# A change to a kernel

A Trainium2 kernel in raw Bass. Each change is traced through the code before it is run; then its result is given, and at the end why.

## The inputs

From the reference program:

~~~python
kernel_name = 'mk_gnn_resnorm_d2_gnn_r8_cd8d7b'
~~~

The reference program's inputs, by name, type and shape:

~~~text
x: float32 [1250, 1024]
src: int32 [40000]
dst: int32 [40000]
edge_type_2: int32 [40000]
L0_gnn_ln_weight: float32 [1024]
L0_gnn_W_rel: float32 [2, 1024, 286]
L0_gnn_W_root: float32 [1024, 286]
L0_gnn_conv_bias: float32 [286]
L0_gnn_wo_weight: float32 [286, 1024]
L1_gnn_ln_in_g: float32 [1024]
L1_gnn_ln_in_b: float32 [1024]
L1_gnn_W1: float32 [1024, 512]
L1_gnn_b1: float32 [512]
L1_gnn_W2: float32 [512, 256]
L1_gnn_b2: float32 [256]
L1_gnn_layer_Wa: float32 [3, 256, 256]
L1_gnn_layer_ba: float32 [3, 256]
L1_gnn_layer_Wb: float32 [3, 256, 256]
L1_gnn_layer_bb: float32 [3, 256]
L1_gnn_layer_ng: float32 [3, 256]
L1_gnn_layer_nb: float32 [3, 256]
L1_gnn_Wd1: float32 [256, 512]
L1_gnn_bd1: float32 [512]
L1_gnn_Wd2: float32 [512, 1024]
L1_gnn_bd2: float32 [1024]
L1_gnn_out_g: float32 [1024]
L1_gnn_out_b: float32 [1024]
~~~

## The kernel

This version passes the check below. Parts that the changes do not touch are left out, as marked.

~~~python
from contextlib import ExitStack
import concourse.bass as bass
from concourse import mybir
ALU = mybir.AluOpType
ACT = mybir.ActivationFunctionType
AX = mybir.AxisListType
F32 = mybir.dt.float32
F32R = mybir.dt.float32r
F16 = mybir.dt.float16
BF16 = mybir.dt.bfloat16
I32 = mybir.dt.int32
N, D, E = 1250, 1024, 40000
P = 125
T = N // P
PM = P // 16 * 16
KD = D // 128
R, F = 2, 286
FW = 3 * F
FH = FW // 2
# ... lines 20 to 25 stand in the diff
LOW = 128
G = E // (P * J)
GP = G + 4
W = 11
NW = -(-N // W)
C = T * W
ND = N + 24
H1, HB, L = 512, 256, 3
K1, K2 = H1 // 128, HB // 128
SPAN = 16
ROUND = 1.5 * 2 ** 18
UG = KD + 1
PIECES = ((0, 1), (1, 2), (2, 4), (4, 6), (6, 8))
C0, CS = 374, 300
CH = [(0, 250), (250, 500), (750, 500)]
LAG = 3
CUT = 416
EPS0, EPS = 1e-6, 1e-5
def graph_kernel(nc, x, src, dst, typ, ln_w, w_rel, w_root, conv_b, wo, g_in, b_in, w1, b1, w2, b2,
                 wa, ba, wb, bb, ng, nb, wd1, bd1, wd2, bd2, g_out, b_out, out):
    with ExitStack() as ctx:
        top = [16512]
        def at(off, name, shape, dt):
            return nc.alloc_sbuf_tensor_at(name, shape, dt, offset=off)
# ... lines 50 to 60 left out
        (adj, ident, eps0, epsc, xt, bign, rs0, zero, rc), base = stack(top[0], [
            ("adj", [P, R, T, ND], F32R), ("ident", [128, 128], F32), ("eps0", [P, 1], F32),
            ("epsc", [P, 1], F32), ("xt", [P, D], F32), ("bign", [1, 2], I32), ("rs0", [P, 1], F32), ("zero", [P, 1], F32), ("rc", [P, 2, 2], F32)])
        y_base = base
        (y_hi, y_lo, y_root), base = stack(base, [
            ("y_hi", [P, T, YH], F32R), ("y_lo", [P, T, 2 * F], F32R), ("y_root", [P, T, F], F32)])
        lo_base = y_base + size([P, T, YH], F32R)
        y_f = at(lo_base, "y_f", [P, T, 2 * F], F32)
        (junk1,), end = stack(lo_base + 8 * 4 * 2 * F, [("junk1", [P, D], F32)])
        assert end <= base - size([P, T, F], F32)
        (src_i, dst_i, typ_i, e_code, e_mark, bounds, lnw8, iota_r), end = stack(base - size([P, T, F], F32), [
            (n, [G, J * P], d) for n, d in (("src_i", I32), ("dst_i", I32), ("typ_i", I32), ("e_code", F32), ("e_mark", F32))] + [
            ("bounds", [G, 2 * H], F32), ("lnw8", [KD, 128], F32), ("iota_r", [128, 128], F32)])
        assert end <= base
        (e_low, e_blk, gaps, ends), end = stack(lo_base + 4 * 4 * 2 * F, [
            ("e_low", [G, J * P], F32), ("e_blk", [G, J * P], F32), ("gaps", [1, 480], F32), ("ends", [1, 2, H * G], F32)])
        assert end <= lo_base + 8 * 4 * 2 * F
        p1 = base
        (w_all, xn, xnT, oh_low, oh_code, iota_c, iota_l, iota_i, edge, farC, codeF, lnw,
         mini, miniF, small1, signs), end1 = stack(p1, [
             ("w_all", [128, KD, FW], F32), ("xn", [P, D], F32), ("xnT", [128, KD, P], F32),
             ("oh_low", [P, 2, H, LOW, JH], BF16), ("oh_code", [P, 2, H, R * C, JH], BF16),
             ("iota_c", [P, R * C, JH], F16), ("iota_l", [P, LOW, JH], F16), ("iota_i", [128, 1], F32),
             ("edge", [P, 2, GP, J], F16), ("farC", [P, GP, J], F32),
             ("codeF", [P, GP, J], F16), ("lnw", [128, KD], F32),
             ("mini", [1, GP * H], I32), ("miniF", [1, GP * H], F32), ("small1", [P, 8], F32), ("signs", [1, 8], F32)])
# ... lines 87 to 93 stand in the diff
        def x_of(v):
            return (xt, xn)[v]
        def x1(t):
            return x1_first[:, t] if t < 6 else x1_rest[:, t - 6] if t < 9 else xt[:]
        adj1 = top[0] + size([P, T, ND], F32)
        adj1_end = top[0] + size([P, R, T, ND], F32)
        (w1_s, w2_s, xh, hT, r1T), end3 = stack(adj1, [
            ("w1_s", [128, KD, H1], F32), ("w2_s", [128, K1, HB], F32), ("xh", [P, 2, D], F32),
            ("hT", [128, KD, 2 * P], F32), ("r1T", [128, K1, 2 * P], F32)])
        (rT, wd1_s, wd2_s, nb_b, wb_s), end = stack(adj1, [
            ("rT", [128, K2, N], F32), ("wd1_s", [128, K2, H1], F32), ("wd2_s", [128, K1, D], F32),
            ("nb_b", [P, L, HB], F32), ("wb_s", [128, K2, HB], F32)])
        z_base = max(end, end3)
        (zT,), end = stack(z_base, [("zT", [128, K2, N], F32)])
        assert end <= adj1_end, (end, adj1_end)
        adj_x = at(top[0], "adj_x", [P, R, T, ND], F32)
        (dT, h3T, x_bo, s5, ot), end5 = stack(top[0], [
            ("dT", [128, K1, 2 * P], F32), ("h3T", [128, K2, 2 * P], F32), ("x_bo", [P, 2, D], F32),
            ("s5", [P, 2, D], F32), ("ot", [P, 2, D], F32)])
        assert end5 <= adj1
        (h, wa_s, h_hi, h_lo, zt, st4, small4, mv4, mv5, sd5, rs5, tl), end4 = stack(y_base, [
            ("h", [P, T, HB], F32), ("wa_s", [128, K2, HB], F32), ("h_hi", [P, T, HB], F32R),
            ("h_lo", [P, T, HB], F32R), ("zt", [P, 5, HB], F32),
# ... lines 117 to 119 left out
        (w5, junk), end = stack(y_base + size([P, T, HB], F32) + size([128, K2, HB], F32) + size([128, K1, 2 * P], F32), [
            ("w5", [P, 2, D], F32), ("junk", [P, D], F32)])
# ... lines 122 to 125 left out
        wo_base = root_base + size([P, 9, D], F32)
        (bd2_b, go_b, bo_b, bb_b, ng_b), end5b = stack(wo_base, [
            ("bd2_b", [P, D], F32), ("go_b", [P, D], F32), ("bo_b", [P, D], F32),
            ("bb_b", [P, L, HB], F32), ("ng_b", [P, L, HB], F32)])
        assert end5b <= wo_base + size([P, 3, D], F32) + size([P, F], F32) + size([P, 5, F], F32)
        pb = ctx.enter_context(nc.psum_tensor("banks", [128, 8, 512], F32))
# ... lines 132 to 137 left out
        def spread(a):
            return a.rearrange("(o d) -> o d", o=1).broadcast_to([P, a.shape[0]])
        x_t, out_t = tiled(x), tiled(out)
        lnw_in, consts_in, x_in = sem("lnw_in"), sem("consts_in"), sem("x_in")
# ... lines 142 to 149 left out
        wo_in, w2_in, wab_in, wd_in, rows_in, fin_in = (sem("wo_in"), sem("w2_in"), sem("wab_in"),
# ... lines 151 to 164 left out
        agg_mm, root_b, cnt_max, cnt_rcp, rel0_added, pre_elu, neg_part, elu_parts, elu_done = (
            sem(n) for n in ("agg_mm", "root_b", "cnt_max", "cnt_rcp", "rel0_added", "pre_elu",
                             "neg_part", "elu_parts", "elu_done"))
        adj_sum, adj_self, yT_ps, yT_copied, wo_mm, res_done, res_stats, res_mv = (
            sem(n) for n in ("adj_sum", "adj_self", "yT_ps", "yT_copied", "wo_mm", "res_done",
# ... lines 170 to 173 left out
        xh_ready, xhT_ps, hT_lo, hT_hi, r1_mm, r1_done, h_mm, h_done = (
            sem(n) for n in ("xh_ready", "xhT_ps", "hT_lo", "hT_hi", "r1_mm", "r1_done", "h_mm",
                             "h_done"))
# ... lines 177 to 201 left out
        def load_w(eng, q):
            ks = slice(*PIECES[q])
            part = slice(ks.start * 128, ks.stop * 128)
            eng.dma_start(w_all[:, ks, 0:F], w_root[part].rearrange("(k p) f -> p k f", p=128)).then_inc(w_in[q], 16)
            for r in range(R):
                eng.dma_start(w_all[:, ks, (r + 1) * F:(r + 2) * F],
                              w_rel[r, part].rearrange("(k p) f -> p k f", p=128)).then_inc(w_in[q], 16)
        def zeros(n):
            return zero[:, 0:1].rearrange("p (a b) -> p a b", a=1).broadcast_to([P, T, n])
        @block.sync
        def _(sp):
            def load_x(t, v):
                for rows in row_parts:
                    sp.dma_start(x_of(v)[rows], x_t[t][rows]).then_inc(xs_in[v], 16)
            load_x(0, 0)
            sp.dma_start(lnw8[:], ln_w.rearrange("(k p) -> k p", p=128)).then_inc(lnw_in, 16)
            for q in range(len(PIECES)):
                load_w(sp, q)
            load_x(1, 1)
            with sp.Fori(0, T // 2 - 1) as i:
                for v in range(2):
                    sp.wait_ge(xnT_ps, i * 4 + 2 * v + 2)
                    sp.wait_ge(xn_sq, i * 2 + v + 1)
                    for rows in row_parts:
                        sp.dma_start(x_of(v)[rows], x_t[bass.ds(i * 2 + v + 2, 1), rows].rearrange("o p d -> (o p) d")).then_inc(xs_in[v], 16)
            sp.wait_ge(xnT_ps, 2 * T - 2)
            sp.wait_ge(xn_sq, T - 1)
            for rows in row_parts:
                sp.dma_start(xt[rows], x_t[0][rows]).then_inc(x_in, 16)
            sp.wait_ge(adj_done, 1)
# ... lines 232 to 240 stand in the diff
                for rows in row_parts:
                    sp.dma_start(xt[rows], x_t[t][rows]).then_inc(x_in, 16)
            for t in range(1, T - 1):
                next_x(t)
                if t <= len(vectors):
                    a, d = vectors[t - 1]
                    with nc.allow_non_contiguous_dma(reason="vectors onto the partitions, 4 bytes each"):
                        sp.dma_start(a[:], column(d)).then_inc(consts_in, 16)
            sp.dma_start(b2_b[:], spread(b2)).then_inc(consts_in, 16)
            sp.wait_ge(agg_mm, T)
            sp.wait_ge(adj_sum, T)
            for f in range(K1):
                cols = slice(f * 128, (f + 1) * 128)
                sp.dma_start(w1_s[:, :, cols], w1[:, cols].rearrange("(k p) f -> p k f", p=128)).then_inc(w1_in[f], 16)
                if f == 1:
                    next_x(T - 1)
            sp.dma_start(w2_s[:], w2.rearrange("(k p) f -> p k f", p=128)).then_inc(w2_in, 16)
            def weights_of(i):
                sp.dma_start(wb_s[:], wb[i].rearrange("(k p) f -> p k f", p=128)).then_inc(wab_in, 16)
                with nc.allow_non_contiguous_dma(reason="a vector onto the partitions, 4 bytes each"):
                    sp.dma_start(ba_c[:], column(ba[i])).then_inc(wab_in, 16)
            def spread_rows(a, d):
                sp.dma_start(a[:], d.rearrange("l d -> (l d)").rearrange("(o d) -> o d", o=1)
# ... lines 264 to 270 stand in the diff
            spread_rows(ng_b, ng)
            sp.wait_ge(h_mm, 1 + T)
            weights_of(0)
            spread_rows(nb_b, nb)
            sp.dma_start(wd1_s[:], wd1.rearrange("(k p) f -> p k f", p=128)).then_inc(wd_in, 16)
            sp.dma_start(wd2_s[:], wd2.rearrange("(k p) f -> p k f", p=128)).then_inc(wd_in, 16)
            for i in range(1, L):
                sp.wait_ge(wb_mm, T * i)
                sp.dma_start(wa_s[:], wa[i].rearrange("(k p) f -> p k f", p=128)).then_inc(wab_in, 16)
                weights_of(i)
            for t in range(T - 1):
                sp.wait_ge(f_done, t + 1)
                for rows in row_parts:
                    sp.dma_start(out_t[t][rows], ot[rows, t % 2]).then_inc(out_done[t % 2], 16)
            sp.wait_ge(f_done, T)
            rows, rest = row_parts
            sp.dma_start(out_t[T - 1][rows, CUT:D], ot[rows, (T - 1) % 2, CUT:D]).then_inc(out_done[(T - 1) % 2], 16)
            sp.wait_ge(half_done, 1)
            sp.dma_start(out_t[T - 1][rest], ot[rest, (T - 1) % 2]).then_inc(out_done[(T - 1) % 2], 16)
            for u in range(2):
                sp.wait_ge(out_done[u], 32 * T // 2)
            sp.wait_ge(out_half, 16)
        @block.gpsimd
        def _(pool):
# ... lines 295 to 301 left out
            for c0 in (0, YH - 2):
                pool.tensor_scalar(y_hi[:, :, c0:c0 + 2], zero[:, 0:1].rearrange("p (a b) -> p a b", a=1).broadcast_to([P, T, 2]),
                                   1.0, None, ALU.add).then_inc(ones_set, 1)
            for t in range(T):
                pool.wait_ge(y_copied, 1 + t + 1)
                pool.tensor_tensor(y_lo[:, t], y_f[:, t], y_hi[:, t, 2:2 + 2 * F], ALU.subtract).then_inc(y_split, 1)
            def second_norm(t):
# ... lines 309 to 311 left out
                pool.tensor_scalar(xh[:, t % 2], x1(t), small2[:, 2, t:t + 1], small2[:, 3, t:t + 1],
# ... lines 313 to 316 left out
            def with_bd2(t):
                pool.wait_ge(xh_ready, t + 1)
                pool.tensor_tensor(x1(t), x1(t), bd2_b[:], ALU.add).then_inc(xb_done, 1)
# ... lines 320 to 332 left out
            with pool.Fori(1, L) as i:
# ... lines 334 to 338 left out
            for t in range(T):
                if t >= 2:
                    pool.wait_ge(o_res, t - 1)
                pool.tensor_tensor(x_bo[:, t % 2], x1(t), bo_b[:], ALU.add).then_inc(xo_done, 1)
        @block.scalar
        def _(act):
# ... lines 345 to 351 left out
            def root_of(t, v):
                act.wait_ge(xn_sq, t + 1)
                act.activation(small1[:, 2 + v:3 + v], small1[:, v:v + 1], ACT.Sqrt, bias=eps0[:, 0:1],
                               scale=1.0 / D).then_inc(xn_sd, 1)
# ... lines 356 to 361 left out
            def evacuate(t, v):
# ... lines 363 to 367 left out
                act.activation(root, pb[0:P, 2 + 2 * v, 0:F], ACT.Copy, scale=rstd)
                act.activation(hi[:, 2:2 + FA], pb[0:P, 2 + 2 * v, F:FH], ACT.Copy, scale=rstd)
                act.activation(hi[:, 2 + FA:2 + 2 * F], pb[0:P, 3 + 2 * v, 0:FH], ACT.Copy, scale=rstd)
                whole = y_f[:, bass.ds(t, 1)].rearrange("p o f -> p (o f)")
                act.activation(whole[:, 0:FA], pb[0:P, 2 + 2 * v, F:FH], ACT.Copy, scale=rstd)
                act.activation(whole[:, FA:2 * F], pb[0:P, 3 + 2 * v, 0:FH], ACT.Copy, scale=rstd).then_inc(y_copied, 1)
            def tile_of_1(t, v, uses, last, cleared=None):
# ... lines 375 to 377 left out
                if not last:
# ... lines 379 to 394 left out
            act.copy(lnw[:], pb[:, 4, 480:480 + KD]).then_inc(lnw_set, 1)
            act.wait_ge(lnw_set, 1)
            act.wait_ge(xnT_ps, 1)
            weigh(0)
            act.wait_ge(xnT_ps, 2)
            weigh(1)
            squares(0, 0)
            root_of(0, 0)
            act.wait_ge(small_set, 3)
            filled(0, slice(0, C0), C0).then_inc(adj_zero, 1)
            act.wait_ge(codes_ready, 1)
            act.copy(farC[:, 0:G], pb[0:P, 1, 0:J * G].rearrange("p (j g) -> p g j", j=J)).then_inc(far_copied, 1)
            act.wait_ge(xnT_ps, 3)
            act.wait_ge(proj_mm, 1 + 1)
            weigh(0)
            squares(1, 1)
            root_of(1, 1)
            evacuate(0, 0)
            with act.Fori(0, T // 2 - 2) as i:
                tile_of_1(i * 2 + 1, 1, i * 32 + 64, False, i * CS + C0)
                tile_of_1(i * 2 + 2, 0, i * 32 + 64, False, i * CS + C0)
            for t in (T - 3, T - 2):
                tile_of_1(t, t % 2, 32 * ((t + 1) // 2) + 32, False)
            tile_of_1(T - 1, 1, None, True)
            def elu_parts_of(t):
# ... lines 420 to 430 stand in the diff
            def first_norm(t):
                act.wait_ge(ln1_shift, t + 1)
                act.activation(x1(t), x1(t), ACT.Identity, scale=small2[:, 0, t:t + 1],
                               bias=small2[:, 1, t:t + 1]).then_inc(x1_ready, 1)
            def second_sd(t):
                act.wait_ge(x1_mv, t + 1)
                act.activation(small2[:, 2, t:t + 1], mv[:, t, 3:4], ACT.Sqrt, bias=epsc[:, 0:1]).then_inc(ln2_sd, 1)
            def weigh_first(c):
                act.wait_ge(r1_mm, 1 + c * K1)
                act.wait_ge(xhT_ps, c * 4 + 1)
                for i in range(4):
# ... lines 442 to 453 stand in the diff
                turned(t - 1)
                if t > 1:
                    first_norm(t - 2)
                elu_parts_of(t)
                if t < T - 1:
                    if t > 1:
# ... lines 460 to 472 stand in the diff
            relus_of_3(0, [1])
            second_sd(T - 1)
            relus_of_3(0, range(2, K1))
            def high_part(t, made):
                act.wait_ge(h_done, 1 + made)
                act.copy(h_hi[:, t], h[:, t]).then_inc(hi_done, 1)
            for c in range(1, T // 2):
                weigh_first(c)
                for t in (2 * c - 2, 2 * c - 1):
                    high_part(t, t + 1)
                relus_of_3(c, range(K1))
            for t in (T - 2, T - 1):
                high_part(t, t + 1)
            def z_copies(i):
                for c, (c0, n) in enumerate(CH):
                    act.wait_ge(z_mm, i * 3 + c + 1)
                    act.copy(zT[:, 0, c0:c0 + n], pb[:, c, 0:n]).then_inc(z_lo, 1)
            def relus_of_a(i, c):
                c0, n = CH[c]
                for f in range(K2 if c == 2 else 1):
                    act.wait_ge(wa_mm, i * 6 + 2 * c + f + 1)
                    act.activation(rT[:, f, c0:c0 + n], pb[:, 3 * f + c, 0:n], ACT.Relu,
                                   bias=ba_c[:, f:f + 1]).then_inc(r_lo, 1)
# ... lines 496 to 499 left out
            with act.Fori(0, L - 1) as i:
# ... lines 501 to 511 left out
            def copies(c):
                act.wait_ge(h3T_ps, c + 1)
                act.wait_ge(d1_mm, 1 + c * K1)
                act.copy(h3T[:].rearrange("p k (u n) -> p u k n", u=2),
                         pb[:, 0 if c < 2 else 6, 0:4 * P].rearrange("p (u k n) -> p u k n", u=2, k=K2)).then_inc(h3T_done, 1)
            def relus(c, blocks):
                for f in blocks:
# ... lines 519 to 523 left out
            def deviation(t, m, mean, squares, done):
# ... lines 525 to 529 left out
                act.activation(sd5[:, u, m:m + 1], sd5[:, u, m + 1:m + 2], ACT.Sqrt, bias=epsc[:, 0:1],
                               scale=1.0 / D).then_inc(done, 1)
# ... lines 532 to 549 left out
            copies(0)
# ... lines 551 to 554 left out
            copies(1)
# ... lines 556 to 561 left out
            copies(2)
# ... lines 563 to 566 left out
            for c in range(1, T // 2):
# ... lines 568 to 575 left out
                if c + 2 < T // 2:
                    copies(c + 2)
# ... lines 578 to 584 left out
            act.activation(junk[:, 512:D], s5[:, u, 512:D], ACT.Square, bias=tl[:, 3:4], accum_out=tl[:, 5:6]).then_inc(f_sq, 1)
            act.wait_ge(f_sq, T)
            act.wait_ge(half_bias, 2)
            act.activation(sd5[:, u, 2:3], tl[:, 5:6], ACT.Sqrt, bias=tl[:, 6:7], scale=1.0 / D).then_inc(f_sd, 1)
# ... lines 589 to 593 left out
            rows = row_parts[0]
            act.dma_start(out_t[t][rows, 0:CUT], ot[rows, u, 0:CUT]).then_inc(out_half, 16)
        @block.tensor
        def _(pe):
            for s in (proj_mm, wo_mm, r1_mm, h_mm, d1_mm, d2_mm,):
                pe.sem_inc(s, 1)
            def turn_edges(f, a):
                for j in range(J):
                    ins = pe.transpose(pb[0:P, f, j * G:(j + 1) * G], a[:, j * P:(j + 1) * P], ident[0:G, 0:G])
# ... lines 603 to 609 left out
            def turn(q, v):
                for i in range(4):
                    k = 4 * q + i
                    ins = pe.transpose(pb[:, 6 + q, i * P:(i + 1) * P], x_of(v)[:, k * 128:(k + 1) * 128], ident[0:P, 0:P])
# ... lines 614 to 620 left out
            def tile_of_1(t, v, g0, odd, rows, uses):
# ... lines 622 to 625 left out
                extra = rows - KD
# ... lines 627 to 649 left out
            pe.transpose(pb[:, 4, 480:480 + KD], lnw8[:], ident[0:KD, 0:KD]).then_inc(lnw_ps, 1)
# ... lines 651 to 654 left out
            for u in range(KD):
# ... lines 656 to 659 left out
                for q, ks in enumerate(PIECES):
                    if u == ks[0]:
                        pe.wait_ge(w_in[q], 48)
                if u == 2:
                    pe.wait_ge(bounds_ready, 1)
                    for i in range(2 * H):
                        ins = pe.transpose(pb[0:1, 4 + i // H, i % H * G:(i % H + 1) * G], bounds[:, i:i + 1], ident[0:G, 0:G])
                    ins.then_inc(bounds_ps, 1)
                if u == 4:
                    pe.wait_ge(lows_ready, 1)
                    turn_edges(0, e_low)
                if u == 5:
                    pe.wait_ge(edges_ready, 1)
                    turn_edges(1, e_code).then_inc(edges_ps, 1)
                if u == KD - 1:
                    pe.wait_ge(xs_in[1], 32)
                    turn(0, 1)
                products(u, 0)
            pe.wait_ge(codes_ready, 1)
            pe.wait_ge(far_copied, 1)
            with pe.Fori(0, T // 2 - 1) as i:
                tile_of_1(i * 2 + 1, 1, i * (2 * UG), 0, UG, i * 32 + 64)
                tile_of_1(i * 2 + 2, 0, i * (2 * UG) + UG, UG % 2, UG, i * 32 + 64)
# ... lines 683 to 708 stand in the diff
                            k = 4 * q + i
# ... lines 710 to 716 stand in the diff
                for f in range(K1):
                    if f == 1:
                        pe.wait_ge(res_done, T)
                    if f >= 2:
# ... lines 721 to 727 stand in the diff
                    turn_chunk(c + 1)
                pe.wait_ge(r1_done, 1 + c * K1 + K1)
                pe.wait_ge(w2_in, 16)
                pe.wait_ge(h_done, 1 + c * 2)
                for u in range(2):
                    for k in range(K1):
                        ins = pe.matmul(pb[0:P, 6 + u, 0:HB], r1T[:, k, u * P:(u + 1) * P], w2_s[:, k],
                                        start=(k == 0), stop=(k == K1 - 1))
                    ins.then_inc(h_mm, 1)
            def relations(kind, a):
                for t in range(T):
                    if t >= 2:
                        pe.wait_ge(pre_elu, t - 1)
                    b = 2 * (t % 2)
                    for s in range(T):
                        if t > 0 and s == (T - 2 if t == 1 else T // 2):
                            turn_elu(t - 1)
                        if s == T - 1 and t == 0:
                            pe.wait_ge(y_split, 2 + T)
                        for r in range(R):
                            w0 = 2 * (1 - r)
                            mine = a[:, r, s, t * P:(t + 1) * P]
                            pe.matmul(pb[0:P, b + r, 0:F + 2], mine, y_hi[:, s, r * (F + 2):(r + 1) * (F + 2)].bitcast(kind),
                                      start=(s == 0), stop=False)
                            ins = pe.matmul(pb[0:P, b + r, w0:w0 + F], mine, y_lo[:, s, r * F:(r + 1) * F].bitcast(kind),
# ... lines 753 to 759 stand in the diff
            pe.wait_ge(y_split, 1 + T)
            with pe.If(big > 0):
                with pe.Fori(0, NW * G) as i:
                    pe.wait_ge(s_onehots, i + 1)
                    count(0).then_inc(s_counts_mm, 1)
                pe.wait_ge(adj_done, 1)
                relations(F32, adj_x)
            with pe.Else():
# ... lines 768 to 777 stand in the diff
                if s < T - 1:
                    return [(False, c, f, part) for f in range(K2) for part in (h_hi, h_lo)
                            for c in range(len(CH))]
                return [(True, c, f, part) for c in range(len(CH)) for f in range(K2)
                        for part in (h_hi, h_lo)]
            def aggregate(s):
                with pe.If(big > 0):
                    for c, (c0, n) in enumerate(CH):
                        for f in range(K2):
                            ins = pe.matmul(pb[:, 3 * f + c, 0:n], h[:, s, f * 128:(f + 1) * 128],
                                            adj_x[:, 0, s, c0:c0 + n], start=(s == 0), stop=(s == T - 1))
                        if s == T - 1:
                            ins.then_inc(z_mm, 1)
                with pe.Else():
                    for s_last, c, f, part in passes(s):
                        c0, n = CH[c]
                        ins = pe.matmul(pb[:, 3 * f + c, 0:n], part[:, s, f * 128:(f + 1) * 128],
                                        adj[:, 0, s, c0:c0 + n], start=(s == 0 and part is h_hi),
                                        stop=(s_last and part is h_lo))
                        if s_last and f == K2 - 1 and part is h_lo:
                            ins.then_inc(z_mm, 1)
            def first(i, c):
                c0, n = CH[c]
# ... lines 801 to 836 left out
            with pe.Fori(0, L - 1) as i:
                layer(i)
            def turn_h(c):
# ... lines 840 to 850 left out
                for u in range(2):
                    for k in range(K2):
                        ins = pe.transpose(pb[:, 0 if c < 2 else 6, (2 * u + k) * P:(2 * u + k + 1) * P],
                                           h[:, 2 * c + u, k * 128:(k + 1) * 128], ident[0:P, 0:P])
# ... lines 855 to 907 left out
            for c in range(1, T // 2):
                last = c + 1 == T // 2
                decode_2(c, 0, 0)
                if not last:
# ... lines 912 to 914 left out
                if not last:
# ... lines 916 to 922 left out
        def _(dve):
# ... lines 924 to 930 left out
            dve.tensor_scalar(ident[:], iota_r[:], iota_i[:, 0:1], None, ALU.is_equal).then_inc(small_set, 1)
            dve.tensor_copy(iota_l[:], iota_r[0:P].rearrange("p (n o) -> p n o", o=1).broadcast_to([P, LOW, JH]))
# ... lines 933 to 988 left out
            def spread_out(a, g, n):
                return a[:, bass.ds(g, 1)].rearrange("p o (q j) -> p (o q) j", q=H).rearrange(
                    "p q (o j) -> p q o j", o=1).broadcast_to([P, H, n, JH])
            def both(a, n):
                return a[:].rearrange("p (o n) j -> p o n j", o=1).broadcast_to([P, H, n, JH])
# ... lines 994 to 1011 left out
            def tile_of_1(t, v, g0, odd, rows, placed):
                base = bases(g0)
                for u in range(rows):
# ... lines 1015 to 1022 left out
                    more = rows == UG or u + 2 < rows
# ... lines 1024 to 1029 left out
                    if u + 1 < rows:
                        base = bases(g + 1)
            def counted(placed):
                with dve.Fori(0, T // 2 - 1) as i:
# ... lines 1034 to 1037 left out
            def far_counted():
# ... lines 1039 to 1041 left out
                dve.tensor_scalar(farC[:], farC[:], float(W), None, ALU.add).then_inc(far_ready, 1)
                dve.tensor_scalar(miniF[:], mini[:], -float(W), None, ALU.add).then_inc(far_ready, 1)
                dve.wait_ge(far_ready, 2)
                with dve.Fori(1, NW + 1) as w:
                    dve.tensor_scalar(farC[:], farC[:], -float(W), None, ALU.add).then_inc(s_codes, 1)
                    dve.tensor_scalar(miniF[:], miniF[:], float(W), float(N), ALU.add, ALU.min).then_inc(s_codes, 1)
                    dve.wait_ge(s_codes, w * 4 - 2)
                    dve.tensor_copy(codeF[:], farC[:]).then_inc(s_codes, 1)
                    dve.tensor_copy(mini[:], miniF[:]).then_inc(s_codes, 1)
                    with dve.Fori(0, G) as g:
                        dve.wait_ge(s_codes, w * 4)
                        lows(g, 0)
                        codes(g, 0, codeF).then_inc(s_onehots, 1)
                        dve.wait_ge(s_counts_mm, w * G - G + g + 1)
                        base = bases(g)
                        for q in range(H):
                            cols = adj_x[:, :, :, bass.ds(base[q], W)]
                            dve.tensor_tensor(cols, cols, window(0, q), ALU.add).then_inc(s_added, 1)
                            dve.wait_ge(s_added, (w * G - G + g) * H + q + 1)
            def after_counts():
                dve.memset(small1[:, 7:8], 0.0).then_inc(adj_done, 1)
                dve.wait_ge(cb_in, 16)
                dve.wait_ge(y_copied, 1 + T)
# ... lines 1065 to 1072 stand in the diff
                counts = pb[0:P, 2 * b:2 * b + 2].rearrange("p r c -> p (r c)")[:, 0:512 + F + 1:512 + F]
                dve.tensor_scalar(rc[:, 0], counts, 1.0, None, ALU.max).then_inc(cnt_max, 1)
                dve.wait_ge(cnt_max, t + 1)
                dve.reciprocal(rc[:, 1], rc[:, 0]).then_inc(cnt_rcp, 1)
                dve.wait_ge(cnt_rcp, t + 1)
                dve.wait_ge(root_b, t + 1)
                dve.scalar_tensor_tensor(sums, pb[0:P, 2 * b, 2:F + 2], rc[:, 1, 0:1], sums, ALU.mult, ALU.add).then_inc(rel0_added, 1)
                dve.wait_ge(rel0_added, t + 1)
                dve.scalar_tensor_tensor(sums, pb[0:P, 2 * b + 1, 0:F], rc[:, 1, 1:2], sums, ALU.mult, ALU.add).then_inc(pre_elu, 1)
                dve.wait_ge(pre_elu, t + 1)
                dve.tensor_scalar(below, sums, 0.0, None, ALU.min).then_inc(neg_part, 1)
                cols = slice(t * P, (t + 1) * P)
                dve.tensor_tensor(adj[:, 0, :, cols], adj[:, 0, :, cols], adj[:, 1, :, cols], ALU.add).then_inc(adj_sum, 1)
                dve.wait_ge(elu_parts, t + 1)
# ... lines 1087 to 1100 stand in the diff
                dve.bn_stats(st2[:, 1], x1(t)[:, 512:D]).then_inc(res_stats, 1)
                dve.wait_ge(res_stats, t + 1)
                dve.bn_aggr(mv[:, t, 0:2], st2[:].rearrange("p a b -> p (a b)")).then_inc(res_mv, 1)
                dve.wait_ge(res_mv, t + 1)
            def shift(t, m, r, sd, rstd, done):
                dve.wait_ge(sd, t + 1)
                dve.reciprocal(small2[:, r, t:t + 1], small2[:, r, t:t + 1]).then_inc(rstd, 1)
                dve.wait_ge(rstd, t + 1)
                dve.scalar_tensor_tensor(small2[:, r + 1, t:t + 1], mv[:, t, m:m + 1], -1.0, small2[:, r, t:t + 1],
                                         ALU.mult, ALU.mult).then_inc(done, 1)
            def first_shift(t):
                shift(t, 0, 0, ln1_sd, ln1_rstd, ln1_shift)
            def second_stats(t):
                dve.wait_ge(x1_ready, t + 1)
                dve.bn_stats(st2[:, 0], x1(t)[:, 0:512])
                dve.bn_stats(st2[:, 1], x1(t)[:, 512:D]).then_inc(x1_stats, 1)
                dve.wait_ge(x1_stats, t + 1)
                dve.bn_aggr(mv[:, t, 2:4], st2[:].rearrange("p a b -> p (a b)")).then_inc(x1_mv, 1)
                dve.wait_ge(x1_mv, t + 1)
            def second_shift(t):
                shift(t, 2, 2, ln2_sd, ln2_rstd, ln2_shift)
            def weigh_turned(c):
                dve.wait_ge(r1_mm, 1 + c * K1)
                for u, q in ((0, 1), (1, 0), (1, 1)):
                    dve.wait_ge(xhT_ps, c * 4 + 2 * u + q + 1)
                    for i in range(4):
                        k = 4 * q + i
                        ins = dve.tensor_scalar(hT[:, k, u * P:(u + 1) * P], pb[:, 2 * u + q, i * P:(i + 1) * P],
# ... lines 1129 to 1135 left out
            def aggregated(adj):
                for t in range(T):
                    relations(t, t % 2, adj)
                    last = t == T - 1
                    if t > 1 and not last:
# ... lines 1141 to 1143 left out
                    if t > 1 and not last:
                        second_shift(t - 2)
                    if t > 0 and not last:
# ... lines 1147 to 1179 left out
            with dve.Fori(1, T // 2 - 1) as c:
# ... lines 1181 to 1185 left out
            def layer(i, last):
# ... lines 1187 to 1217 left out
                for t in range(T):
                    if t + 1 < T and not (last and t == 1):
                        stats(t + 1)
                    update(t)
                    if last and t == 1:
                        stats(t + 1)
            with dve.Fori(0, L - 1) as i:
                layer(i, False)
            layer(L - 1, True)
            def decoded(t):
# ... lines 1228 to 1232 left out
                dve.scalar_tensor_tensor(s5[:, u], pb[0:P, 2 + 2 * u:4 + 2 * u].rearrange("p a b -> p (a b)"), 1.0,
                                         x1(t), ALU.mult, ALU.add, accum_out=mv5[:, u, 0:1]).then_inc(o_sum, 1)
                dve.wait_ge(o_sum, t + 1)
                dve.tensor_scalar(mv5[:, u, 1:2], mv5[:, u, 0:1], -1.0 / D, None, ALU.mult).then_inc(o_mv, 1)
# ... lines 1237 to 1242 left out
            def weighed(t):
# ... lines 1244 to 1254 left out
                dve.tensor_scalar(mv5[:, u, 3:4], mv5[:, u, 2:3], -1.0 / D, None, ALU.mult).then_inc(f_mv, 1)
            def half_sum(t, q, total):
                u = t % 2
                part = slice(q * 512, (q + 1) * 512)
                return dve.scalar_tensor_tensor(s5[:, u, part], pb[0:P, 2 + 2 * u + q], 1.0, x1(t)[:, part], ALU.mult, ALU.add,
# ... lines 1260 to 1280 left out
            dve.tensor_scalar(mv5[:, u, 1:2], mv5[:, u, 0:1], tl[:, 0:1], -1.0 / D, ALU.add, ALU.mult).then_inc(o_mv, 1)
# ... lines 1282 to 1293 left out
            dve.tensor_scalar(mv5[:, u, 3:4], tl[:, 1:2], tl[:, 2:3], -1.0 / D, ALU.add, ALU.mult).then_inc(f_mv, 1)
# ... lines 1295 to 1301 left out
            dve.scalar_tensor_tensor(tl[:, 6:7], tl[:, 4:5], 1.0 / D, tl[:, 6:7], ALU.mult, ALU.subtract).then_inc(half_bias, 1)
# ... lines 1303 to 1305 left out
            dve.tensor_scalar(ot[:, u, CUT:D], s5[:, u, CUT:D], rs5[:, u, 1:2], rs5[:, u, 2:3], ALU.mult,
# ... lines 1307 to 1312 left out
def kernel(**inputs):
# ... lines 1314 to 1323 left out
    out = nc.dram_tensor("out_x", (N, D), F32, kind="ExternalOutput").ap()
# ... lines 1325 to 1327 left out
~~~

## The check

Each version is built for the chip and then run in the instruction-level simulator with its race detector on. The run must end, and the outputs must be finite and agree with the reference within bounds. A version can fail by a data race, a semaphore race, a deadlock, NaN or inf, wrong values, a read of memory that it has not written, or a refusal by the build. The simulator fills memory that was never written with NaN and refuses most reads of bytes that still belong to an earlier tile.

## Change 1, to the kernel above

~~~diff
--- before.py
+++ after.py
@@ -20,6 +20,7 @@
 FA = F // 2
 YH = 2 * F + 4
 FB = [128, 128, F - 256]
+Q, QW = 4, D // 4
 J = 4
 H = 2
 JH = J // H
@@ -87,7 +88,7 @@
         root_base = p1 - size([P, T, F], F32)
         (x1_rest, x1_first, wo_s, cb_b, ybuf, yT, tails, mv, small2, st2, b2_b, g_c, b_c, b1_c, ba_c, bd1_c), end2 = stack(root_base, [
             ("x1_rest", [P, 3, D], F32), ("x1_first", [P, 6, D], F32), ("wo_s", [128, 3, D], F32), ("cb_b", [P, F], F32),
-            ("ybuf", [P, 5, F], F32), ("yT", [128, 3, P], F32), ("tails", [P, 64], F32), ("mv", [P, T, 4], F32),
+            ("ybuf", [P, 5, F], F32), ("yT", [128, 3, P], F32), ("tails", [P, 32 * Q], F32), ("mv", [P, T, 4], F32),
             ("small2", [P, 4, T + 2], F32), ("st2", [P, 2, 6], F32),
             ("b2_b", [P, HB], F32), ("g_c", [128, KD], F32), ("b_c", [128, KD], F32),
             ("b1_c", [128, K1], F32), ("ba_c", [128, K2], F32), ("bd1_c", [128, K1], F32)])
@@ -232,9 +233,9 @@
             sp.wait_ge(proj_mm, 1 + 2 * T)
             sp.dma_start(cb_b[:], spread(conv_b)).then_inc(cb_in, 16)
             sp.dma_start(wo_s[:, 0:2, :], wo[0:256].rearrange("(k p) d -> p k d", p=128)).then_inc(wo_in, 16)
-            for q in range(2):
-                sp.dma_start(wo_s[32 * q:32 * q + FB[2], 2, q * 512:(q + 1) * 512],
-                             wo[256:F, q * 512:(q + 1) * 512]).then_inc(wo_in, 16)
+            for q in range(Q):
+                sp.dma_start(wo_s[32 * q:32 * q + FB[2], 2, q * QW:(q + 1) * QW],
+                             wo[256:F, q * QW:(q + 1) * QW]).then_inc(wo_in, 16)
             vectors = ((g_c, g_in), (b_c, b_in), (b1_c, b1), (bd1_c, bd1))
             def next_x(t):
                 sp.wait_ge(res_done, t)
@@ -264,7 +265,7 @@
                              .broadcast_to([P, L * HB]).rearrange("p (l d) -> p l d", l=L)).then_inc(rows_in, 16)
             sp.wait_ge(rel0_added, T)
             sp.dma_start(wa_s[:], wa[0].rearrange("(k p) f -> p k f", p=128)).then_inc(wab_in, 16)
-            sp.wait_ge(wo_mm, 1 + 2 * T)
+            sp.wait_ge(wo_mm, 1 + Q * T)
             for a, d in ((bd2_b, bd2), (go_b, g_out), (bo_b, b_out)):
                 sp.dma_start(a[:], spread(d)).then_inc(fin_in, 16)
             spread_rows(bb_b, bb)
@@ -420,11 +421,11 @@
                 act.wait_ge(neg_part, t + 1)
                 act.activation(ybuf[:, 2], ybuf[:, 1], ACT.Exp)
                 act.activation(ybuf[:, 3], ybuf[:, 0], ACT.Relu).then_inc(elu_parts, 1)
-            def turned(t):
+            def turned(t, b=4):
                 act.wait_ge(yT_ps, t + 1)
-                act.wait_ge(wo_mm, 1 + 2 * t)
-                act.copy(yT[:, 0:2].rearrange("p k n -> p (k n)"), pb[:, 4, 0:2 * P])
-                act.copy(yT[0:64, 2], pb[0:64, 4, 2 * P:3 * P]).then_inc(yT_copied, 1)
+                act.wait_ge(wo_mm, 1 + Q * t)
+                act.copy(yT[:, 0:2].rearrange("p k n -> p (k n)"), pb[:, b, 0:2 * P])
+                act.copy(yT[:, 2], pb[:, b + 1, 0:P]).then_inc(yT_copied, 1)
             def first_sd(t):
                 act.wait_ge(res_mv, t + 1)
                 act.activation(small2[:, 0, t:t + 1], mv[:, t, 1:2], ACT.Sqrt, bias=epsc[:, 0:1]).then_inc(ln1_sd, 1)
@@ -442,12 +443,12 @@
                     ins = act.activation(hT[:, i, 0:P], pb[:, 0, i * P:(i + 1) * P], ACT.Identity,
                                          scale=g_c[:, i:i + 1], bias=b_c[:, i:i + 1])
                 ins.then_inc(hT_lo, 1)
-            def relus_of_3(c, blocks):
+            def relus_of_3(c, blocks, b0=4):
                 for f in blocks:
                     if f == 0:
                         act.wait_ge(h_mm, 1 + c * 2)
                     act.wait_ge(r1_mm, 1 + c * K1 + f + 1)
-                    act.activation(r1T[:, f], pb[:, 4 + f % 2, 0:2 * P],
+                    act.activation(r1T[:, f], pb[:, b0 if f == 0 else 4 + f % 2, 0:2 * P],
                                    ACT.Relu, bias=b1_c[:, f:f + 1]).then_inc(r1_done, 1)
             elu_parts_of(0)
             for t in range(1, T):
@@ -460,13 +461,13 @@
                         second_sd(t - 2)
                     first_sd(t - 1)
             act.wait_ge(adj_sum, T)
-            turned(T - 1)
+            turned(T - 1, 2)
             act.wait_ge(consts_in, 16 * 5)
             weigh_first(0)
             first_sd(T - 2)
             second_sd(T - 3)
             first_norm(T - 2)
-            relus_of_3(0, [0])
+            relus_of_3(0, [0], 0)
             first_sd(T - 1)
             second_sd(T - 2)
             first_norm(T - 1)
@@ -683,26 +684,30 @@
             pe.wait_ge(big_ready, 1)
             big = pe.value_load(bign[0:1, 0:1], min_val=0, max_val=1)
             tile_of_1(T - 1, 1, (T - 2) * UG, 0, G - (T - 2) * UG, None)
-            def turn_elu(t):
+            def turn_elu(t, b=4):
                 pe.wait_ge(elu_done, t + 1)
+                if t > 0 and b == 4:
+                    pe.wait_ge(res_done, t)
                 for i in range(2):
-                    pe.transpose(pb[:, 4, i * P:(i + 1) * P], ybuf[:, 4, i * 128:(i + 1) * 128], ident[0:P, 0:P])
-                pe.transpose(pb[0:64, 4, 2 * P:3 * P], tails[:], ident[0:P, 0:P]).then_inc(yT_ps, 1)
+                    pe.transpose(pb[:, b, i * P:(i + 1) * P], ybuf[:, 4, i * 128:(i + 1) * 128], ident[0:P, 0:P])
+                pe.transpose(pb[:, b + 1, 0:P], tails[:], ident[0:P, 0:P]).then_inc(yT_ps, 1)
             def project(t):
                 pe.wait_ge(yT_copied, t + 1)
                 if t > 0:
                     pe.wait_ge(res_done, t)
-                for q in range(2):
+                for q in range(Q):
                     for i in range(2):
-                        pe.matmul(pb[0:P, 5 + q], yT[:, i], wo_s[:, i, q * 512:(q + 1) * 512],
+                        pe.matmul(pb[0:P, 4 + q, 512 - QW:512], yT[:, i], wo_s[:, i, q * QW:(q + 1) * QW],
                                   start=(i == 0), stop=False)
-                for q in range(2):
+                for q in range(Q):
                     rows = slice(32 * q, 32 * q + FB[2])
-                    ins = pe.matmul(pb[0:P, 5 + q], yT[rows, 2], wo_s[rows, 2, q * 512:(q + 1) * 512],
+                    ins = pe.matmul(pb[0:P, 4 + q, 512 - QW:512], yT[rows, 2], wo_s[rows, 2, q * QW:(q + 1) * QW],
                                     start=False, stop=True)
                     ins.then_inc(wo_mm, 1)
-            def turn_chunk(c):
+            def turn_chunk(c, shared=False):
                 for u in range(2):
+                    if shared and u == 1:
+                        pe.wait_ge(yT_copied, T)
                     pe.wait_ge(xh_ready, c * 2 + u + 1)
                     for q in range(2):
                         for i in range(4):
@@ -710,7 +715,7 @@
                             ins = pe.transpose(pb[:, 2 * u + q, i * P:(i + 1) * P],
                                                xh[:, u, k * 128:(k + 1) * 128], ident[0:P, 0:P])
                         ins.then_inc(xhT_ps, 1)
-            def chunk_of_3(c, last):
+            def chunk_of_3(c, last, b0=4):
                 pe.wait_ge(hT_lo, 1 + c + 1)
                 pe.wait_ge(hT_hi, 1 + c + 1)
                 pe.wait_ge(r1_done, 1 + c * K1)
@@ -721,7 +726,7 @@
                         pe.wait_ge(r1_done, 1 + c * K1 + f - 1)
                     pe.wait_ge(w1_in[f], 16)
                     for k in range(KD):
-                        ins = pe.matmul(pb[:, 4 + f % 2, 0:2 * P], w1_s[:, k, f * 128:(f + 1) * 128], hT[:, k],
+                        ins = pe.matmul(pb[:, b0 if f == 0 else 4 + f % 2, 0:2 * P], w1_s[:, k, f * 128:(f + 1) * 128], hT[:, k],
                                         start=(k == 0), stop=(k == KD - 1))
                     ins.then_inc(r1_mm, 1)
                 if not last:
@@ -753,7 +758,7 @@
                                             start=False, stop=(s == T - 1))
                     ins.then_inc(agg_mm, 1)
                     if t == 1:
-                        pe.wait_ge(wo_in, 48)
+                        pe.wait_ge(wo_in, 16 + 16 * Q)
                     if t > 0:
                         project(t - 1)
             pe.wait_ge(ones_set, 2)
@@ -768,10 +773,11 @@
                 pe.wait_ge(adj_done, 1)
                 relations(F32R, adj)
             pe.wait_ge(pre_elu, T)
-            turn_elu(T - 1)
-            turn_chunk(0)
+            turn_elu(T - 1, 2)
+            turn_chunk(0, True)
             project(T - 1)
-            with pe.Fori(0, T // 2 - 1) as c:
+            chunk_of_3(0, False, 0)
+            with pe.Fori(1, T // 2 - 1) as c:
                 chunk_of_3(c, False)
             chunk_of_3(T // 2 - 1, True)
             def passes(s):
@@ -1065,8 +1071,8 @@
                 dve.memset(tails[:], 0.0).then_inc(tails_set, 1)
                 dve.wait_ge(tails_set, 1)
             sums, below, exps, above, elu = (ybuf[:, i] for i in range(5))
-            def twice(a):
-                return a[:, 256:F].rearrange("p (o n) -> p o n", o=1).broadcast_to([P, 2, FB[2]])
+            def copies(a):
+                return a[:, 256:F].rearrange("p (o n) -> p o n", o=1).broadcast_to([P, Q, FB[2]])
             def relations(t, b, adj):
                 dve.tensor_tensor(sums, y_root[:, t], cb_b[:], ALU.add).then_inc(root_b, 1)
                 dve.wait_ge(agg_mm, t + 1)
@@ -1087,14 +1093,14 @@
                 if t > 0:
                     dve.wait_ge(yT_ps, t)
                 dve.scalar_tensor_tensor(elu[:, 0:256], exps[:, 0:256], -1.0, above[:, 0:256], ALU.add, ALU.add)
-                dve.scalar_tensor_tensor(tails[:].rearrange("p (q n) -> p q n", q=2)[:, :, 0:FB[2]], twice(exps), -1.0,
-                                         twice(above), ALU.add, ALU.add).then_inc(elu_done, 1)
+                dve.scalar_tensor_tensor(tails[:].rearrange("p (q n) -> p q n", q=Q)[:, :, 0:FB[2]], copies(exps), -1.0,
+                                         copies(above), ALU.add, ALU.add).then_inc(elu_done, 1)
                 dve.wait_ge(adj_sum, t + 1)
                 dve.tensor_tensor(adj[:, 0, t, cols], adj[:, 0, t, cols], ident[0:P, 0:P], ALU.add).then_inc(adj_self, 1)
             def residual(t):
-                dve.wait_ge(wo_mm, 1 + 2 * (t + 1))
+                dve.wait_ge(wo_mm, 1 + Q * (t + 1))
                 dve.wait_ge(x_in, 32 * (t + 1))
-                dve.scalar_tensor_tensor(x1(t), xt[:], 2.0, pb[0:P, 5:7].rearrange("p a b -> p (a b)"),
+                dve.scalar_tensor_tensor(x1(t).rearrange("p (q n) -> p q n", q=Q), xt[:].rearrange("p (q n) -> p q n", q=Q), 2.0, pb[0:P, 4:8, 512 - QW:512],
                                          ALU.mult, ALU.add).then_inc(res_done, 1)
                 dve.wait_ge(res_done, t + 1)
                 dve.bn_stats(st2[:, 0], x1(t)[:, 0:512])
~~~

### Trace

1. Hunks in order.
 - Constants `Q, QW = 4, 256`.
 - `tails` grows from 64 to 128 fp32, so later members of that stack move 256 bytes.
 - SP: four tail loads into `wo_s` at partitions 0/32/64/96, on `wo_in`.
 - SP: the wait before the `bd2_b` loads becomes `1 + Q * T`.
 - ACT `turned(t, b=4)`: reads banks b and b+1, with a new `wo_mm` count.
 - ACT `relus_of_3(..., b0)`: bank of block 0. The calls use `turned(T - 1, 2)` and `relus_of_3(0, [0], 0)`.
 - PE `turn_elu`, `project`, `turn_chunk`, `chunk_of_3`: banks and waits.
 - PE: `wo_in` wait of `16 + 16 * Q`.
 - PE: chunk 0 is peeled from the loop.
 - DVE: `copies` replaces `twice`; `tails` is written as [P,4,30]; `residual` reads banks 4:8, columns 256:512.

2. Space. `tails` adds 256 bytes, so the end is added up with 32-byte rounding. From 16512: `adj` 101920 gives 118432, `ident` 512 gives 118944, and six small tensors plus `xt` 4288 give 123232. `y_hi` 23040, `y_lo` 22880 and `y_root` 11456 give p1 = 180608. `root_base` is 169152. `x1` 36864 and `wo_s` 12288 give 218304. Then 1152 + 5728 + 1504 + 512 + 160 + 192 + 64 + 1024 + 5*32 = 10496 gives 228800. The trn2 partition holds 229376 bytes, which leaves fewer than 600. The hidden allocation helper may round otherwise; without rounding the end is lower.

3. What now lies under the moved buffers? `tails` sits at p1+46080 to p1+46592, and `mini` spans p1+45936 to p1+46608 (rounded sums), so its old 256 bytes were inside `mini` as well. The memset follows `dve.wait_ge(y_copied, 1 + T)` in `after_counts`, after DVE's use of `mini`. `b2_b` still covers `small1`; its load comes after the `next_x` waits on `res_done`, later than the last scaling read. Closed.

4. Weights. `wo_in` receives 16 + 4*16 = 80, and PE waits for `16 + 16 * Q` = 80. Rows 96:126 stay inside 128 partitions. FB[2] = 30, so source rows 256:286 match. Columns q*256 to (q+1)*256 cover D.

5. Tails. DVE writes columns 32q to 32q+30 of 128; the rest comes from `dve.memset(tails[:], 0.0)`. The transpose [125,128] -> [128,125] fits `pb[:, b + 1, 0:P]`, and ACT copies all 128 rows into `yT[:, 2]`. The matmul reads `yT[rows, 2]` and `wo_s[rows, 2, ...]` on the same 30 partitions. Unloaded rows 30, 31 and so on are never read. DVE overwrites `tails` only after `dve.wait_ge(yT_ps, t)`.

6. Is a start at partition 96 legal? The Trainium skill's tensor-engine page gives starts 0/32/64/96 and measured a four-row packing; 30 rows fit one strip. Whether this builder adds a restriction cannot be seen. Row tiles writing one bank at once would collide, by the PSUM page. Here the four tails go to banks 4, 5, 6, 7, one row group each. Each bank's earlier writes in the same group (i=0 and i=1) used all the row groups, and matmuls complete in program order. Closed by `4 + q`.

7. Accumulation bits. In bank 4+q the order is i=0 with start, i=1, then the tail without start. `first_mm` clears bits of the whole 2 KiB bank, the transposed columns 0:250 included, but leaves their data. No other group is open in that bank. The sum is right.

8. Bank sharing, t=0. `turn_elu(0)` writes banks 4 and 5; ACT reads them after `yT_ps` 1. `project(0)` waits for `yT_copied` 1 and then writes 4..7. `residual(0)` waits for `wo_mm` 1+4 = 5, which is the initial 1 plus four increments. `turn_elu(1)` waits for `res_done` 1, so DVE has left the banks.
 Middle, t=5: `turn_elu(5)` needs `res_done` 5; ACT's read for t=4 ended before `project(4)`. `turned(5)` waits for `wo_mm` 21 = 1+4*5, all reads of the old `yT`. Closed.

9. Does the earlier `res_done` wait close a cycle? `turn_elu(t)` sits in PE iteration t+1, before its `agg_mm`. It needs `residual(t-1)`. The `aggregated` calls are partly hidden, but ACT's printed order fixes them: `first_sd(t - 1)` comes before `elu_parts_of(t+1)`, and DVE `relations(t+1)` waits for those parts. So `residual(t-1)` must precede that point, or the passing code would hang.
 Could it still sit between the start of `relations(t+1)` and that wait? The printed body of `relations` has no residual call there, so it precedes `relations(t+1)`. Its inputs are `project(t-1)`, issued at the end of PE iteration t, and `x_in`, from `next_x(t-1)`. At t=8, `residual(7)` belongs to DVE step 8, which is not the last. No cycle.

10. Last tile. `relations(9)` uses b=2, banks 2 and 3. PE waits for `pre_elu` 10, past both sums and the counts, then transposes into 2 and 3. It skips the `res_done` wait, which is right because the banks that DVE may still be reading are 4..7, not 2 and 3. `turn_chunk(0, True)` fills banks 0 and 1 for u=0, last read by `relations(8)`. For u=1 it waits for `yT_copied` 10 before touching banks 2 and 3. ACT `turned(9, 2)` waits for `yT_ps` 10 and `wo_mm` 37, both already issued, plus `adj_sum`. `project(9)` waits for `res_done` 9; `residual(8)` depends on `project(8)`, already issued. No cycle shows.

11. Chunk 0. Block 0 writes bank 0 after `hT_lo` 2, which marks ACT's read of bank 0 as ended. ACT reads it with b0=0 after `r1_mm` 2. Block 1 waits for `res_done` 10, then uses bank 5. Block 2 uses bank 4 after `r1_done` 2; block 3 uses bank 5 after `r1_done` 3. Does `turn_chunk(1)` overwrite bank 0 under the relu? The wait `1 + c * K1 + f - 1` at f=2 is 2, the block 0 relu. The h products in banks 6 and 7 also follow `res_done` 10.

12. Loop counts. Chunk 0, then Fori(1, 4) gives 1, 2, 3, then chunk 4: five chunks. On ACT the later chunks keep bank 4 for block 0, like PE. `wo_mm` ends at 41 = 1+4*10, SP's wait before it overwrites `wo_s`.

13. `residual` shapes: output, `xt` and PSUM are all [P,4,256]. One tensor input lies in PSUM, as the Trainium skill's PSUM page allows. In-place x1(9)=xt keeps the same element order. `copies` in DVE is local to its function, apart from ACT's `copies`.

14. Weighing. No fault was found. The riskiest access is the bank 4/5 transpose beside the residual's read, closed by `pe.wait_ge(res_done, t)` in `turn_elu`. The remaining doubts are a builder limit on a matmul operand at partition 96 and the fewer than 600 bytes left. The forecast is a pass.

Verdict before the run: it passes the check (chance of passing: 82 in 100).

### Result

The version passed the check. It also gave the right result on a Trainium2 chip.

## Why change 1 passed

A near version failed with a data race:

~~~text
PsumBankConflict: PSUM bank conflict (core 0): DVE READ(banks) and the earlier PE WRITE(banks) both use PSUM bank 4, partitions 0-31, and nothing orders them: the earlier instruction is PE instruction #1156 and engine DVE is only synchronized with PE instructions through #1148.
Prior Instruction I-2961 :  PE Matmult out=[dt.float32@banks_set+2048:[[4096, 128], [1, 250]]] in=[dt.float32@hT_110_set+1750:[[2000, 128], [1, 250]], dt.float32@w1_s_107_set+3584:[[4096, 128], [1, 128]]] start_tensor_calc=False stop_tensor_calc=True tile_size=(128, 128) tile_position=(0, 0)  update:S[r1_mm]++1
[cut]
~~~

From that version to this one (the hunks that bear on the fault; 6 others are left out):

~~~diff
--- before.py
+++ after.py
@@ -444,10 +444,10 @@
                                          scale=g_c[:, i:i + 1], bias=b_c[:, i:i + 1])
                 ins.then_inc(hT_lo, 1)
-            def relus_of_3(c, blocks):
+            def relus_of_3(c, blocks, b0=4):
                 for f in blocks:
                     if f == 0:
                         act.wait_ge(h_mm, 1 + c * 2)
                     act.wait_ge(r1_mm, 1 + c * K1 + f + 1)
-                    act.activation(r1T[:, f], pb[:, 4 + f % 2, 0:2 * P],
+                    act.activation(r1T[:, f], pb[:, b0 if f == 0 else 4 + f % 2, 0:2 * P],
                                    ACT.Relu, bias=b1_c[:, f:f + 1]).then_inc(r1_done, 1)
             elu_parts_of(0)
@@ -468,5 +468,5 @@
             second_sd(T - 3)
             first_norm(T - 2)
-            relus_of_3(0, [0])
+            relus_of_3(0, [0], 0)
             first_sd(T - 1)
             second_sd(T - 2)
@@ -714,5 +716,5 @@
                                                xh[:, u, k * 128:(k + 1) * 128], ident[0:P, 0:P])
                         ins.then_inc(xhT_ps, 1)
-            def chunk_of_3(c, last):
+            def chunk_of_3(c, last, b0=4):
                 pe.wait_ge(hT_lo, 1 + c + 1)
                 pe.wait_ge(hT_hi, 1 + c + 1)
@@ -725,5 +727,5 @@
                     pe.wait_ge(w1_in[f], 16)
                     for k in range(KD):
-                        ins = pe.matmul(pb[:, 4 + f % 2, 0:2 * P], w1_s[:, k, f * 128:(f + 1) * 128], hT[:, k],
+                        ins = pe.matmul(pb[:, b0 if f == 0 else 4 + f % 2, 0:2 * P], w1_s[:, k, f * 128:(f + 1) * 128], hT[:, k],
                                         start=(k == 0), stop=(k == KD - 1))
                     ins.then_inc(r1_mm, 1)
@@ -772,8 +774,9 @@
                 relations(F32R, adj)
             pe.wait_ge(pre_elu, T)
-            turn_elu(T - 1)
-            turn_chunk(0)
+            turn_elu(T - 1, 2)
+            turn_chunk(0, True)
             project(T - 1)
-            with pe.Fori(0, T // 2 - 1) as c:
+            chunk_of_3(0, False, 0)
+            with pe.Fori(1, T // 2 - 1) as c:
                 chunk_of_3(c, False)
             chunk_of_3(T // 2 - 1, True)
~~~

The place most easily broken is the first w1 block of chunk 0. `residual(T - 1)` reads banks 4 to 7 (`pb[0:P, 4:8, 512 - QW:512]`), and `chunk_of_3` waits for `res_done` only at `if f == 1`. Block 0 therefore runs with nothing ordering it against that read.

In this version `chunk_of_3(0, False, 0)` puts block 0 in bank 0. Its last reader there, ACT's `weigh_first(0)`, is closed by `pe.wait_ge(hT_lo, 1 + c + 1)`. ACT reads the result from the same bank through `relus_of_3(0, [0], 0)`. Banks 5 and 4 are used only after `pe.wait_ge(res_done, T)`.

The near version wrote block 0 with `pb[:, 4 + f % 2, 0:2 * P]`. The message's write has offset 2048, which is 4*512, so bank 4. Its `w1_s` offset 3584 is k=7 of block 0, and `hT` offset 1750 is k=7. It names a DVE read of bank 4 but no DVE instruction; `residual(T - 1)` is the likely one. Disjoint columns do not help: the Trainium skill's PSUM page says two engines on one bank and quadrant collide whatever the bytes, and the message applies the same rule. That this line alone would cure the near version is not run.

The trace in hindsight. The forecast was right. Step 11 decided it: block 0 goes to bank 0 after `hT_lo` 2, and block 1 waits for `res_done` 10. Step 3 is false in "`mini` spans p1+45936 to p1+46608": rounded to 32 bytes it spans p1+45952 to p1+46624. The old `tails` at p1+46080 to p1+46336 still lies inside it. Step 14 named the `turn_elu` transposes as riskiest; the near version, whose `turn_elu` is not printed, was reported at block 0 instead. Step 2 rested on the hidden allocation helper, steps 3 and 9 partly on left-out DVE lines, and step 11 on the unprinted initial counts of `r1_done` and `hT_lo`. The run settles the builder doubt over partition 96 and the space doubt; the chip result was right too.

To carry over. When a PSUM read by one engine is widened to more banks, list every access of another engine to each added bank, reads included, and find what orders each of them against that read; a wait placed at a later loop index does not cover index 0.
